# A change to a kernel

A Trainium2 kernel in raw Bass. Each change is traced through the code before it is run; then its result is given, and at the end why.

## The inputs

From the reference program:

~~~python
kernel_name = 'mk_flamingo_gated_d2_seqx_r2_9564f7'
~~~

The reference program's inputs, by name, type and shape:

~~~text
x: float32 [2, 1024, 512]
ctx_512: float32 [2, 2048, 256]
g_xattn: float32 [2]
g_ffn: float32 [2]
L0_xattn_Wk: float32 [512, 512]
L0_xattn_bk: float32 [512]
L0_xattn_Wq: float32 [512, 512]
L0_xattn_bq: float32 [512]
L0_xattn_Wv: float32 [512, 512]
L0_xattn_bv: float32 [512]
L0_xattn_Wck: float32 [256, 512]
L0_xattn_bck: float32 [512]
L0_xattn_Wcq: float32 [512, 512]
L0_xattn_bcq: float32 [512]
L0_xattn_Wcv: float32 [256, 512]
L0_xattn_bcv: float32 [512]
L0_xattn_Wp: float32 [512, 512]
L0_xattn_bp: float32 [512]
L0_ffn_Ws: float32 [512, 8]
L0_ffn_bs: float32 [8]
L0_ffn_W1: float32 [8, 512, 2048]
L0_ffn_b1: float32 [8, 2048]
L0_ffn_W2: float32 [8, 2048, 512]
L0_ffn_b2: float32 [8, 512]
L1_xattn_Wq: float32 [512, 512]
L1_xattn_bq: float32 [512]
L1_xattn_Wk: float32 [256, 512]
L1_xattn_bk: float32 [512]
L1_xattn_Wv: float32 [256, 512]
L1_xattn_bv: float32 [512]
L1_xattn_Wo: float32 [512, 512]
L1_xattn_bo: float32 [512]
L1_ffn_Wr: float32 [512, 8]
L1_ffn_W1: float32 [8, 512, 2048]
L1_ffn_b1: float32 [8, 2048]
L1_ffn_W2: float32 [8, 2048, 512]
L1_ffn_b2: float32 [8, 512]
~~~

## The kernel

This version passes the check below. Parts that the changes do not touch are left out, as marked.

~~~python
from contextlib import ExitStack
import concourse.bass as bass
import numpy as np
from concourse import mybir
F32 = mybir.dt.float32
F32R = mybir.dt.float32r
BF16 = mybir.dt.bfloat16
FP16 = mybir.dt.float16
I32 = mybir.dt.int32
ALU = mybir.AluOpType
ACT = mybir.ActivationFunctionType
AX = mybir.AxisListType
P = 128
B, T, D = 2, 1024, 512
TC, CC = 2048, 256
HEADS, HD = 16, 32
GH = P // HD
NG = HEADS // GH
UNITS = B * NG
BLK = 512
N = B * T
NTILE = N // P
E, F = 8, 2048
FT = F // P
SCALE = float(np.float32(1.0 / np.sqrt(HD)))
EPS = 1e-5
LOW = -1e30
DMA = 16
class Phase:
    def __init__(self, nc, name):
        self.nc, self.name, self.stack, self.sems = nc, name, ExitStack(), []
    def __enter__(self):
        self.stack.__enter__()
        return self
# ... lines 35 to 42 left out
    def sb(self, name, shape, dtype=F32):
        return self.stack.enter_context(self.nc.sbuf_tensor(f"{self.name}_{name}", shape, dtype))
    def ps(self, name, shape=(P, BLK), dtype=F32):
        return self.stack.enter_context(self.nc.psum_tensor(f"{self.name}_{name}", list(shape), dtype))
    def sem(self, name):
        self.sems.append(self.stack.enter_context(self.nc.semaphore(f"{self.name}_{name}")))
        return self.sems[-1]
# ... lines 50 to 63 left out
            def _(sp):
                sp.dma_start(c["gates"][:, 0:2], g_xattn.partition_broadcast(P)).then_inc(loaded, DMA)
                sp.dma_start(c["gates"][:, 2:4], g_ffn.partition_broadcast(P)).then_inc(loaded, DMA)
            @block.gpsimd
            def _(pool):
                pool.memset(zero[:, :], 0.0).then_inc(filled, 1)
                pool.memset(c["onesf"][:, :], 1.0).then_inc(filled, 1)
                pool.memset(c["eps"][:, :], EPS)
                pool.iota(sloti[:, :], pattern=[[1, BLK]], base=0, channel_multiplier=0).then_inc(filled, 1)
                pool.wait_ge(filled, 3)
                pool.affine_select(out=c["ident"][:, :], in_=zero[:, :], compare_op=ALU.not_equal, fill=1.0,
                                   base=0, pattern=[[-1, P]], channel_multiplier=1)
                pool.affine_select(out=tri[:, 0, :], in_=zero[:, :], compare_op=ALU.is_ge, fill=LOW,
                                   base=0, pattern=[[-1, P]], channel_multiplier=1)
                pool.affine_select(out=tri[:, 1, :], in_=zero[:, :], compare_op=ALU.is_ge, fill=LOW,
                                   base=0, pattern=[[1, P]], channel_multiplier=-1)
                pool.affine_select(out=tri[:, 2, :], in_=c["onesf"][:, :], compare_op=ALU.is_gt, fill=0.0,
                                   base=0, pattern=[[1, P]], channel_multiplier=-1).then_inc(made, 1)
            @block.vector
            def _(dve):
                dve.wait_ge(made, 1)
                dve.tensor_copy(c["identr"][:, :], c["ident"][:, :])
                dve.tensor_copy(c["maskq"][:, :], tri[:, 0, :])
                dve.tensor_copy(c["maskk"][:, :], tri[:, 1, :])
                dve.tensor_copy(c["lowerb"][:, :], tri[:, 2, :])
                dve.tensor_copy(c["onesb"][:, :], c["onesf"][:, :])
                dve.tensor_copy(c["slot"][:, :], sloti[:, :]).then_inc(done, 1)
                dve.wait_ge(done, 1)
            @block.scalar
            def _(act):
                act.wait_ge(loaded, 2 * DMA)
                act.activation(c["tanhg"][:, :], c["gates"][:, :], ACT.Tanh).then_inc(ends, 1)
                act.wait_ge(ends, 1)
    return c
def project(nc, name, c, src, tokens, width, norm, rows_out, cols_out):
    C, NT, J = width // P, BLK // P, tokens // BLK
    units = 4 * (len(rows_out) + len(cols_out))
    n_rows = 4 * len(rows_out)
    RING = 4
    PAIRS = B * J // 2
    NORM_AT = 2 if units > 4 else 0
    TURN_AT = max(units // 2, 3)
# ... lines 106 to 131 left out
        before = [sum(stores[q] for q in range(k % RING, k, RING)) for k in range(units)]
# ... lines 133 to 141 left out
            def _(sp):
                for s in range(RING):
                    sp.sem_inc(stored[s], 1)
                for n, (w, bias, _) in enumerate(rows_out + cols_out):
                    if n >= 2:
                        sp.wait_ge(w_low, n - 1)
                    sp.dma_start(raw[:, n % 2, :, :], w.rearrange("(c p) n -> p c n", p=P)).then_inc(raw_in[n % 2], DMA)
                    if n < len(rows_out):
                        with nc.allow_non_contiguous_dma(reason="512 biases, once"):
                            sp.dma_start(br[:, n, :], bias.rearrange("(m p) -> p m", p=P)).then_inc(biases, DMA)
                    else:
                        sp.dma_start(bc[:, n - len(rows_out), :], bias.partition_broadcast(P)).then_inc(biases, DMA)
                with sp.Fori(0, B) as b:
                    with sp.Fori(0, J) as j:
                        i = b * J + j
                        for k in range(units):
                            sp.wait_ge(evacuated, i * units + (RING + k + 1))
                            s = k % RING
                            if k < n_rows:
                                dst = rows_out[k // 4][2]
                                for half, part in ((0, high), (1, lowp)):
                                    sp.dma_start(dst[bass.ds(b * NG + k % 4, 1), :, half, bass.ds(j * BLK, BLK)]
                                                 .rearrange("u p n -> (u p) n"),
                                                 part[:, s, :].bitcast(F32)).then_inc(stored[s], DMA)
                            else:
                                n, t = (k - n_rows) // 4, k % 4
                                dst = cols_out[n][2]
                                sp.dma_start(dst[bass.ds(b * NG, NG), bass.ds(j * BLK + t * P, P), :]
                                             .rearrange("g p f -> p g f"),
                                             vout[:, s, :].rearrange("p (g f) -> p g f", f=P)
                                             ).then_inc(stored[s], DMA)
                for s in range(RING):
                    sp.wait_ge(stored[s], DMA * whole[s] * B * J + 1)
            @block.gpsimd
            def _(pool):
                pool.dma_start(xin[:, :, :], src[0:BLK, :].rearrange("(t p) d -> p t d", p=P)).then_inc(x_in, DMA)
                with pool.Fori(1, B * J) as i:
                    pool.wait_ge(x_used, i)
                    pool.sem_inc(x_asked, 1)
                    pool.dma_start(xin[:, :, :], src[bass.ds(i * BLK, BLK), :].rearrange("(t p) d -> p t d", p=P)
                                   ).then_inc(x_in, DMA)
            @block.tensor
            def _(pe):
                def turn_tokens(i):
                    pe.wait_ge(normed, i + 1)
                    for ch in range(C):
                        pe.wait_ge(xT_ready, i * C + (ch + 1))
                        for t in range(NT):
                            mm = pe.transpose(turn[ch % 2][:, t * P:(t + 1) * P], xn[:, t, ch * P:(ch + 1) * P],
                                              c["ident"][:, :])
                        mm.then_inc(turned, 1)
                def body(i, par, last):
                    pe.wait_ge(xT_ready, i * C + (C + 2))
                    for k in range(units):
                        if k == TURN_AT and not last:
                            turn_tokens(i + 1)
                        if k % 4 == 0:
                            pe.wait_ge(w_low, k // 4 + 1)
                        pe.wait_ge(evacuated, i * units + (k + 1))
                        t = k % 4
                        part = slice(t * P, (t + 1) * P)
                        n = 0
                        for ch in range(C):
                            for w, x in ((wH, xH), (wH, xL), (wL, xH)):
                                w, x = w[k // 4][:, ch, :], x[par][:, ch, :]
                                if k < n_rows:
                                    w = w[:, part]
                                    mm = pe.matmul(bank[k % RING][:, :], w, x, start=n == 0, stop=n == 3 * C - 1)
                                else:
                                    x = x[:, part]
                                    mm = pe.matmul(bank[k % RING][:, :], x, w, start=n == 0, stop=n == 3 * C - 1)
                                n += 1
                        mm.then_inc(product, 1)
                pe.sem_inc(product, 1)
                turn_tokens(0)
                loop(pe, body)
            @block.scalar
            def _(act):
                def deviation(i):
                    if norm:
                        act.wait_ge(var_ready, i + 1)
                        act.activation(std[:, :], mv[:, :, 1], ACT.Sqrt, bias=c["eps"][:, :]).then_inc(std_ready, 1)
                def turned_high(i, par, first=False):
                    for ch in range(C):
                        act.wait_ge(turned, i * C + (ch + 1))
                        if not first and ch == 0:
                            act.wait_ge(product, (i - 1) * units + 1)
                        act.activation(xH[par][:, ch, :], turn[ch % 2][:, :], ACT.Copy).then_inc(x_high, 1)
                def body(i, par, last):
                    for k in range(units):
                        if k == NORM_AT and not last:
                            deviation(i + 1)
                        if k == TURN_AT and not last:
                            turned_high(i + 1, 1 - par)
                        if k >= n_rows:
                            continue
                        act.wait_ge(product, i * units + (k + 2))
                        act.wait_ge(stored[k % RING], i * (DMA * whole[k % RING]) + (DMA * before[k] + 1))
                        act.activation(high[:, k % RING, :], bank[k % RING][:, :], ACT.Identity,
                                       bias=br[:, k // 4, k % 4:k % 4 + 1]).then_inc(split_high, 1)
                deviation(0)
                for n in range(units // 4):
                    act.wait_ge(raw_in[n % 2], DMA * (n // 2 + 1))
                    act.activation(wH[n][:, :, :], raw[:, n % 2, :, :], ACT.Copy).then_inc(w_high, 1)
                    if n == 0:
                        turned_high(0, 0, True)
                act.wait_ge(biases, DMA * (units // 4))
                loop(act, body)
# ... lines 250 to 314 left out
QB = 256
STEP = 2
LEAD = 4
class Unit:
    def __init__(self, keys, causal, q_src, k_src, v_src, y_dst, row):
        self.keys, self.causal, self.row = keys, causal, row
        self.q_src, self.k_src, self.v_src, self.y_dst = q_src, k_src, v_src, y_dst
class Job:
    def __init__(self, unit, u, qb, first):
# ... lines 324 to 327 left out
        else:
            self.blocks = [(kb, 0, False) for kb in range(unit.keys // P)]
        self.steps = len(self.blocks) // STEP
        self.last = first + self.steps - 1
        self.groups = []
        for t in range(QB // P):
            n = (qb * (QB // P) + t + 1) * P if unit.causal else unit.keys
            self.parts = -(-n // BLK)
            for part in range(self.parts):
                cols = min(BLK, n - part * BLK)
                self.groups.append((t, part, cols, unit.causal and part == self.parts - 1))
        whole = [kb for kb, n0, masked in self.blocks if not masked]
        inner = [kb for kb in whole if kb < len(self.blocks) - 3]
        self.pooled = [kb for kb in inner if kb < 2 or kb % 2 == 0] if len(inner) > 2 else []
    def adds(self, step=None):
        below = [kb for kb in self.pooled if step is None or kb < step * STEP]
        return max(0, len(below) - 1)
class Plan:
    def __init__(self, units):
        self.units, self.jobs, n = units, [], 0
        for u, unit in enumerate(units):
            for qb in range(T // QB):
                self.jobs.append(Job(unit, u, qb, n))
                n += self.jobs[-1].steps
        self.steps = n
        self.job_of = [j for j, job in enumerate(self.jobs) for _ in range(job.steps)]
        self.first_of = [min(j.first for j in self.jobs if j.u == u) for u in range(len(units))]
        self.last_of = [max(j.last for j in self.jobs if j.u == u) for u in range(len(units))]
        self.groups = [(j, g) for j, job in enumerate(self.jobs) for g in range(len(job.groups))]
        self.groups_before = [sum(len(x.groups) for x in self.jobs[:j]) for j in range(len(self.jobs) + 1)]
        self.groups_at = {m: [] for m in range(-1, n)}
        due = [self.jobs[j].first - LEAD for j, _ in self.groups]
        done = 0
        while done < len(due) and due[done] <= 0:
            self.groups_at[-1].append(done)
            done += 1
        for m in range(n):
            need, k = 0, 0
            for g in range(done, len(due)):
                k += 1
                if due[g] - m > 24:
                    break
                need = max(need, -(-k // (due[g] - m + 1)))
            now = self.jobs[self.job_of[m]]
            for _ in range(max(need, 1)):
                if done == len(due):
                    break
                j = self.groups[done][0]
                if j > self.job_of[m] + 3 or self.jobs[j].u > now.u + 1:
                    break
                self.groups_at[m].append(done)
                done += 1
        assert done == len(due)
        at = {g: m for m, gs in self.groups_at.items() for g in gs}
        self.max_at = [at[self.groups_before[j + 1] - 1] for j in range(len(self.jobs))]
        self.turn_at = {m: [] for m in range(-1, n)}
        for j, job in enumerate(self.jobs):
            m = self.max_at[j]
            self.turn_at[m + 2 if m >= 0 and m + 2 < n else -1 if m < 0 else m].append(j)
            assert m < 0 or m + 2 < job.first
        self.item, self.turn_item, k = {}, [0] * len(self.jobs), 0
        for j in self.turn_at[-1]:
            self.turn_item[j], k = k, k + 1
        for m in range(n):
            for i in range(3):
                self.item[m, i], k = k, k + 1
            for j in self.turn_at[m]:
                self.turn_item[j], k = k, k + 1
            self.item[m, 3], k = k, k + 1
        self.items = k
        self.unit_max_at = [max(self.max_at[j] for j, x in enumerate(self.jobs) if x.u == u) for u in range(len(units))]
        self.unit_groups = [max(self.groups_before[j + 1] for j, x in enumerate(self.jobs) if x.u == u)
                            for u in range(len(units))]
    def adds(self, m):
        done = sum(x.adds() for x in self.jobs if x.last < m)
        return done + sum(x.adds(m - x.first) for x in self.jobs if x.first < m <= x.last)
    def ends(self, m):
        j = self.job_of[m]
        return j if self.jobs[j].last == m else None
def attention(nc, name, c, units):
    plan = Plan(units)
    jobs, N_STEPS, N_JOBS = plan.jobs, plan.steps, len(plan.jobs)
    KEYS = max(u.keys for u in units)
    RING, SC, DEEP, BUFS = 3, 3, 4, 2
    ROWS = GH * QB // P
    with Phase(nc, name) as ph:
        KS = [ph.sb(f"keys{b}", [P, GH, KEYS], F32R) for b in range(BUFS)]
        QS = [ph.sb(f"queries{b}", [P, GH, T], F32R) for b in range(BUFS)]
        VS = [ph.sb(f"values{b}", [P, KEYS // P, P]) for b in range(BUFS)]
        KN = [ph.sb(f"keysn{b}", [P, KEYS], F32R) for b in range(BUFS)]
        QN = [ph.sb(f"queriesn{b}", [P, T], F32R) for b in range(BUFS)]
        probs = ph.sb("probs", [P, RING, STEP, GH, QB])
        psums = ph.sb("psums", [P, 2, GH, QB])
        parts = [ph.sb(f"parts{d}", [P, GH, QB // P, KEYS // BLK]) for d in range(DEEP)]
        top = ph.sb("top", [P, 2, ROWS])
        topT = ph.sb("topT", [ROWS, 2, P], F32R)
        both = [ph.sb(f"both{d}", [P, 2, QB]) for d in range(DEEP)]
        den = [ph.sb(f"den{d}", [P, GH * QB // P]) for d in range(DEEP)]
        inv = [ph.sb(f"inv{d}", [P, GH * QB // P]) for d in range(DEEP)]
        over = [ph.sb(f"over{d}", [P, QB]) for d in range(DEEP)]
        y = [ph.sb(f"y{d}", [P, QB]) for d in range(DEEP)]
        rows = [nc.dram_tensor(f"{name}_rows{d}", (GH, QB), F32).ap() for d in range(DEEP)]
        sc = ph.ps("sc", (P, SC, BLK))
        mx = ph.ps("mx", (P, GH, BLK))
        acc = ph.ps("acc", (P, 2, QB))
        (scored, exped, valued, max_ready, max_read, top_ready, job_done, drained, inverted, normed, added,
         ones_set) = (ph.sem(x) for x in ("scored", "exped", "valued", "max_ready", "max_read", "top_ready",
                                          "job_done", "drained", "inverted", "normed", "added", "ones_set"))
        flat_in = [ph.sem(f"flat_in{b}") for b in range(BUFS)]
        stack_in = [ph.sem(f"stack_in{b}") for b in range(BUFS)]
        row_set, den_in, inv_out, over_in, y_out = ([ph.sem(f"{x}{d}") for d in range(DEEP)] for x in
                                                    ("row_set", "den_in", "inv_out", "over_in", "y_out"))
        FLAT, STACK, ROW = 2, 10, QB // P
        def load_flat(sp, u, piece):
            unit, b = units[u], u % BUFS
            if piece == 0:
                sp.dma_start(KN[b][:, 0:unit.keys].bitcast(F32), unit.k_src[unit.row, :, 0, :]).then_inc(flat_in[b], DMA)
            else:
                sp.dma_start(QN[b][:, :].bitcast(F32), unit.q_src[unit.row, :, 0, :]).then_inc(flat_in[b], DMA)
        def load_stack(sp, u, piece):
            unit, b = units[u], u % BUFS
            row, t = piece % 3, unit.keys // P // 4
            if piece < 3:
                half = (0, 1, 0)[row]
                sp.dma_start(KS[b][row * HD:(row + 1) * HD, :, 0:unit.keys].bitcast(F32),
                             unit.k_src[unit.row, :, half, :].rearrange("(h d) n -> d h n", d=HD)
                             ).then_inc(stack_in[b], DMA)
            elif piece < 6:
                half = (0, 0, 1)[row]
                sp.dma_start(QS[b][row * HD:(row + 1) * HD, :, :].bitcast(F32),
                             unit.q_src[unit.row, :, half, :].rearrange("(h d) n -> d h n", d=HD)
                             ).then_inc(stack_in[b], DMA)
            else:
                k0 = (piece - 6) * t
                sp.dma_start(VS[b][:, k0:k0 + t, :],
                             unit.v_src[unit.row, k0 * P:(k0 + t) * P, :].rearrange("(t p) f -> p t f", p=P)
                             ).then_inc(stack_in[b], DMA)
        with nc.Block() as block:
            @block.sync
            def _(sp):
                def set_row(j):
                    job = jobs[j]
                    sp.wait_ge(exped, plan.turn_item[j] + 1)
                    if job.u >= BUFS:
                        sp.wait_ge(valued, plan.last_of[job.u - BUFS] + 1)
                    q0 = job.qb * QB
                    for t in range(QB // P):
                        sp.dma_start(QS[job.u % BUFS][3 * HD:3 * HD + 1, :, q0 + t * P:q0 + (t + 1) * P].bitcast(F32),
                                     topT[t * GH:(t + 1) * GH, j % 2, :].bitcast(F32)
                                     ).then_inc(row_set[j % DEEP], DMA)
                def take_den(j):
                    d = j % DEEP
                    sp.wait_ge(drained, j + 1)
                    sp.dma_start(den[d][:, :], both[d][0:P:HD, 1, :]).then_inc(den_in[d], DMA)
                def put_inv(j):
                    d = j % DEEP
                    sp.wait_ge(inverted, j + 1)
                    sp.dma_start(rows[d].rearrange("h (r q) -> (h r) q", r=HD), inv[d][:, :]).then_inc(inv_out[d], DMA)
                def take_over(j):
                    d = j % DEEP
                    sp.wait_ge(inv_out[d], DMA * (j // DEEP + 1))
                    for h in range(GH):
                        sp.dma_start(over[d][h * HD:(h + 1) * HD, :], rows[d][h, :].partition_broadcast(HD)
                                     ).then_inc(over_in[d], DMA)
                def store(j):
                    d, job = j % DEEP, jobs[j]
                    sp.wait_ge(normed, j + 1)
                    sp.dma_start(job.unit.y_dst[job.unit.row, :, job.qb * QB:(job.qb + 1) * QB], y[d][:, :]
                                 ).then_inc(y_out[d], DMA)
                for piece in range(FLAT):
                    load_flat(sp, 0, piece)
                for piece in range(STACK):
                    load_stack(sp, 0, piece)
                for piece in range(FLAT):
                    load_flat(sp, 1, piece)
                for j in plan.turn_at[-1]:
                    set_row(j)
                for piece in range(STACK):
                    load_stack(sp, 1, piece)
                for m in range(N_STEPS + 8):
                    for back, move in ((2, take_den), (3, put_inv), (4, take_over), (7, store)):
                        if 0 <= m - back < N_STEPS and plan.ends(m - back) is not None:
                            move(plan.ends(m - back))
                    for j in plan.turn_at.get(m, ()):
                        set_row(j)
                    for u in range(len(units) - BUFS):
                        piece = m - max(plan.unit_max_at[u], 0) - 1
                        if 0 <= piece < FLAT:
                            sp.wait_ge(max_ready, plan.unit_groups[u])
                            load_flat(sp, u + BUFS, piece)
                        for piece in range(2 * (m - plan.last_of[u] - 1), 2 * (m - plan.last_of[u])):
                            if 0 <= piece < STACK:
                                sp.wait_ge(valued, plan.last_of[u] + 1)
                                load_stack(sp, u + BUFS, piece)
                for d in range(DEEP):
                    sp.wait_ge(y_out[d], DMA * len(range(d, N_JOBS, DEEP)))
            @block.gpsimd
            def _(pool):
                for b in range(BUFS):
                    pool.memset(KS[b][3 * HD:3 * HD + 1, :, :].bitcast(F32), 1.0).then_inc(ones_set, 1)
                def normalize(j):
                    d = j % DEEP
                    pool.wait_ge(over_in[d], GH * DMA * (j // DEEP + 1))
                    if j >= DEEP:
                        pool.wait_ge(y_out[d], DMA * (j // DEEP))
                    pool.tensor_tensor(y[d][:, :], both[d][:, 0, :], over[d][:, :], ALU.mult).then_inc(normed, 1)
                for m in range(N_STEPS + 8):
                    if 0 <= m - 6 < N_STEPS and plan.ends(m - 6) is not None:
                        normalize(plan.ends(m - 6))
                    if m >= N_STEPS:
                        continue
                    j = plan.job_of[m]
                    job, s = jobs[j], m - jobs[j].first
                    here = [kb for kb in job.pooled if kb // STEP == s]
                    k = plan.adds(m)
                    ps = psums[:, j % 2, :, :]
                    for kb in here:
                        at = probs[:, m % RING, kb % STEP, :, :]
                        if kb == job.pooled[0]:
                            continue
                        pool.wait_ge(exped, plan.item[m, 2 * (kb % STEP) + 1] + 1)
                        if kb == job.pooled[1]:
                            if j >= 2:
                                pool.wait_ge(job_done, j - 1)
                            pool.tensor_tensor(ps, probs[:, m % RING, 0, :, :], at, ALU.add).then_inc(added, 1)
                        else:
                            pool.wait_ge(added, k)
                            pool.tensor_tensor(ps, ps, at, ALU.add).then_inc(added, 1)
                        k += 1
            @block.tensor
            def _(pe):
                def maxima(k):
                    j, g = plan.groups[k]
                    job, (t, part, cols, masked) = jobs[j], jobs[j].groups[g]
                    b = job.u % BUFS
                    if job.qb == 0 and g == 0:
                        pe.wait_ge(flat_in[b], FLAT * DMA * (job.u // BUFS + 1))
                    if k:
                        pe.wait_ge(max_read, k)
                    q0 = (job.qb * (QB // P) + t) * P
                    for h in range(GH):
                        rows_h = slice(h * HD, (h + 1) * HD)
                        mm = pe.matmul(mx[:, h, 0:cols], QN[b][rows_h, q0:q0 + P],
                                       KN[b][rows_h, part * BLK:part * BLK + cols], start=True, stop=True)
                    if masked:
                        for h in range(GH):
                            mm = pe.matmul(mx[:, h, cols - P:cols], c["identr"][:, :], c["maskq"][:, :],
                                           start=False, stop=True, skip_group_check=True)
                    mm.then_inc(max_ready, 1)
                def turn(j):
                    item = plan.turn_item[j]
                    pe.wait_ge(top_ready, j + 1)
                    if item >= SC:
                        pe.wait_ge(exped, item - SC + 1)
                    pe.transpose(sc[0:ROWS, item % SC, 0:P], top[:, j % 2, :], c["ident"][:, :]).then_inc(scored, 1)
                def scores(m, i):
                    j, item = plan.job_of[m], plan.item[m, i]
                    job = jobs[j]
                    b = job.u % BUFS
                    if m == job.first and i == 0:
                        if job.qb == 0:
                            pe.wait_ge(stack_in[b], STACK * DMA * (job.u // BUFS + 1))
                        pe.wait_ge(row_set[j % DEEP], ROW * DMA * (j // DEEP + 1))
                    if item >= SC:
                        pe.wait_ge(exped, item - SC + 1)
                    kb, n0, masked = job.blocks[(m - job.first) * STEP + i // 2]
                    for half in range(2):
                        h = 2 * (i % 2) + half
                        out = sc[:, item % SC, half * QB:(half + 1) * QB]
                        mm = pe.matmul(out[:, n0:], KS[b][0:3 * HD + 1, h, kb * P:(kb + 1) * P],
                                       QS[b][0:3 * HD + 1, h, job.qb * QB + n0:(job.qb + 1) * QB], start=True, stop=True)
                        if masked:
                            mm = pe.matmul(out[:, n0:n0 + P], c["identr"][:, :], c["maskk"][:, :],
                                           start=False, stop=True, skip_group_check=True)
                    mm.then_inc(scored, 1)
                def values(m):
                    j = plan.job_of[m]
                    job = jobs[j]
                    b = job.u % BUFS
                    pe.wait_ge(exped, plan.item[m, 3] + 1)
                    if m == job.first and j:
                        pe.wait_ge(drained, j)
                    here = job.blocks[(m - job.first) * STEP:(m - job.first + 1) * STEP]
                    for i, (kb, n0, _) in enumerate(here):
                        for h in range(GH):
                            mm = pe.matmul(acc[h * HD:(h + 1) * HD, 0, n0:], VS[b][:, kb, h * HD:(h + 1) * HD],
                                           probs[:, m % RING, i, h, n0:], start=kb == 0,
                                           stop=kb == len(job.blocks) - 1, skip_group_check=True)
                    for i, (kb, n0, _) in enumerate(here):
                        if kb in job.pooled:
                            continue
                        for h in range(GH):
                            mm = pe.matmul(acc[h * HD:(h + 1) * HD, 1, n0:], c["onesf"][:, 0:HD],
                                           probs[:, m % RING, i, h, n0:], start=False, stop=False,
                                           skip_group_check=True)
                    mm.then_inc(valued, 1)
                    if m == job.last:
                        if job.pooled:
                            pe.wait_ge(added, plan.adds(m + 1))
                            for h in range(GH):
                                mm = pe.matmul(acc[h * HD:(h + 1) * HD, 1, :], c["onesf"][:, 0:HD],
                                               psums[:, j % 2, h, :], start=False, stop=True, skip_group_check=True)
                            mm.then_inc(job_done, 1)
                        else:
                            pe.wait_ge(valued, m + 1)
                            pe.sem_inc(job_done, 1)
                pe.wait_ge(ones_set, BUFS)
                for k in plan.groups_at[-1]:
                    maxima(k)
                for j in plan.turn_at[-1]:
                    turn(j)
                for m in range(N_STEPS + 1):
                    if m < N_STEPS:
                        scores(m, 0)
                        scores(m, 1)
                        for k in plan.groups_at[m]:
                            maxima(k)
                        scores(m, 2)
                    if m:
                        values(m - 1)
                    if m < N_STEPS:
                        for j in plan.turn_at[m]:
                            turn(j)
                        scores(m, 3)
            @block.scalar
            def _(act):
                def turned(j):
                    item = plan.turn_item[j]
                    act.wait_ge(scored, item + 1)
                    if j >= 2:
                        act.wait_ge(row_set[(j - 2) % DEEP], ROW * DMA * ((j - 2) // DEEP + 1))
                    act.activation(topT[:, j % 2, :], sc[0:ROWS, item % SC, 0:P], ACT.Copy, scale=-1.0
                                   ).then_inc(exped, 1)
                def exponent(m, i):
                    job, item = jobs[plan.job_of[m]], plan.item[m, i]
                    _, n0, _ = job.blocks[(m - job.first) * STEP + i // 2]
                    if m >= RING and i == 0:
                        act.wait_ge(valued, m - RING + 1)
                        if plan.adds(m - RING + 1):
                            act.wait_ge(added, plan.adds(m - RING + 1))
                    act.wait_ge(scored, item + 1)
                    heads = slice(2 * (i % 2), 2 * (i % 2) + 2)
                    act.activation(probs[:, m % RING, i // 2, heads, n0:],
                                   sc[:, item % SC, :].rearrange("p (h q) -> p h q", q=QB)[:, :, n0:],
                                   ACT.Exp, scale=SCALE).then_inc(exped, 1)
                def drain(j):
                    d = j % DEEP
                    act.wait_ge(job_done, j + 1)
                    if j >= DEEP:
                        act.wait_ge(normed, j - DEEP + 1)
                    act.activation(both[d][:, :, :], acc[:, :, :], ACT.Copy).then_inc(drained, 1)
                for j in plan.turn_at[-1]:
                    turned(j)
                for m in range(N_STEPS + 1):
                    if m < N_STEPS:
                        for i in range(3):
                            exponent(m, i)
                    if m and plan.ends(m - 1) is not None:
                        drain(plan.ends(m - 1))
                    if m < N_STEPS:
                        for j in plan.turn_at[m]:
                            turned(j)
                        exponent(m, 3)
            @block.vector
            def _(dve):
                def reduce(k):
                    j, g = plan.groups[k]
                    t, part, cols, _ = jobs[j].groups[g]
                    dve.wait_ge(max_ready, k + 1)
                    dve.tensor_reduce(parts[j % DEEP][:, :, t, part], mx[:, :, 0:cols], AX.X, ALU.max
                                      ).then_inc(max_read, 1)
                    if g == len(jobs[j].groups) - 1:
                        dve.wait_ge(max_read, k + 1)
                        if j >= 2:
                            dve.wait_ge(exped, plan.turn_item[j - 2] + 1)
                        dve.tensor_reduce(top[:, j % 2, :].rearrange("p (t h) -> p h t", h=GH),
                                          parts[j % DEEP][:, :, :, 0:jobs[j].parts], AX.X, ALU.max
                                          ).then_inc(top_ready, 1)
                def invert(j):
                    d = j % DEEP
                    dve.wait_ge(den_in[d], DMA * (j // DEEP + 1))
                    if j >= DEEP:
                        dve.wait_ge(inv_out[d], DMA * (j // DEEP))
                    dve.reciprocal(inv[d][:, :], den[d][:, :]).then_inc(inverted, 1)
                for k in plan.groups_at[-1]:
                    reduce(k)
                for m in range(N_STEPS + 3):
                    if m < N_STEPS:
                        for k in plan.groups_at[m]:
                            reduce(k)
                    if 0 <= m - 2 < N_STEPS and plan.ends(m - 2) is not None:
                        invert(plan.ends(m - 2))
def out_stage(nc, name, c, yT, w_out, b_out, gate, res, dst, xn_dst, w_router, b_router, logits):
    C, NT, J = D // P, BLK // P, T // BLK
    with Phase(nc, name) as ph:
        wo = ph.sb("wo", [P, C, D])
        bo = ph.sb("bo", [P, D])
        wr = ph.sb("wr", [P, C, E])
        br = ph.sb("br", [P, E])
        yin = [ph.sb(f"yin{n}", [P, C, BLK]) for n in range(len(yT))]
        yt = ph.sb("yt", [P, C, BLK]) if len(yT) > 1 else yin[0]
        y_ready = ph.sem("y_ready")
        xres = ph.sb("xres", [P, NT, D])
        xnew = ph.sb("xnew", [P, NT, D])
        tmp = ph.sb("tmp", [P, NT, D])
        xn = ph.sb("xn", [P, NT, D])
        xT = ph.sb("xT", [P, C, BLK])
        stats = ph.sb("stats", [P, NT, 6])
        mv = ph.sb("mv", [P, NT, 2])
        std = ph.sb("std", [P, NT])
        rstd = ph.sb("rstd", [P, NT])
        bank = [ph.ps(f"bank{n}") for n in range(4)]
        turn = [ph.ps(f"turn{n}") for n in range(2)]
        lg = ph.ps("lg", (P, NT, E))
        (weights, y_in, res_in, used, product, sum_ready, stats_ready, var_ready, std_ready, rstd_ready, xn_ready,
         turned, xT_ready, routed, copied, x_stored, xn_stored, cleared) = (
            ph.sem(x) for x in ("weights", "y_in", "res_in", "used", "product", "sum_ready", "stats_ready",
                                "var_ready", "std_ready", "rstd_ready", "xn_ready", "turned", "xT_ready", "routed",
                                "copied", "x_stored", "xn_stored", "cleared"))
        banks_read = ph.sem("banks_read")
        n_weights = 4 if b_router is not None else 3
        BLOCKS = B * J
        with nc.Block() as block:
            @block.sync
            def _(sp):
                sp.dma_start(wo[:, :, :], w_out.rearrange("(c p) n -> p c n", p=P)).then_inc(weights, DMA)
                sp.dma_start(bo[:, :], b_out.partition_broadcast(P)).then_inc(weights, DMA)
                sp.dma_start(wr[:, :, :], w_router.rearrange("(c p) n -> p c n", p=P)).then_inc(weights, DMA)
                if b_router is not None:
                    sp.dma_start(br[:, :], b_router.partition_broadcast(P)).then_inc(weights, DMA)
                def rows(tensor, i):
                    return tensor[i * BLK:(i + 1) * BLK, :].rearrange("(t p) d -> p t d", p=P)
                for i in range(BLOCKS + 1):
                    if i < BLOCKS:
                        if i > 0:
                            if len(yT) > 1:
                                sp.wait_ge(y_ready, i)
                            else:
                                sp.wait_ge(product, i * NT)
                        for tile, y in zip(yin, yT):
                            sp.dma_start(tile[:, :, :], y[i // J * NG:(i // J + 1) * NG, :,
                                                          i % J * BLK:(i % J + 1) * BLK]
                                         .rearrange("g p n -> p g n")).then_inc(y_in, DMA)
                        if i > 0:
                            sp.wait_ge(sum_ready, i)
                        sp.dma_start(xres[:, :, :], rows(res, i)).then_inc(res_in, DMA)
                    if i > 0:
                        sp.wait_ge(sum_ready, i)
                        sp.dma_start(rows(dst, i - 1), xnew[:, :, :]).then_inc(x_stored, DMA)
                        sp.wait_ge(xn_ready, i)
                        sp.dma_start(rows(xn_dst, i - 1), xn[:, :, :]).then_inc(xn_stored, DMA)
                sp.wait_ge(x_stored, DMA * BLOCKS)
                sp.wait_ge(xn_stored, DMA * BLOCKS)
            @block.tensor
            def _(pe):
                pe.wait_ge(weights, DMA * n_weights)
                def products(i, first=False):
                    if len(yT) > 1:
                        pe.wait_ge(y_ready, i + 1)
                    else:
                        pe.wait_ge(y_in, i * DMA + DMA)
                    if not first:
                        pe.wait_ge(banks_read, i)
                    for t in range(NT):
                        for ch in range(C):
                            mm = pe.matmul(bank[t][:, :], yt[:, ch, t * P:(t + 1) * P], wo[:, ch, :],
                                           start=ch == 0, stop=ch == C - 1)
                        mm.then_inc(product, 1)
                def scores(i):
                    pe.wait_ge(xn_ready, i)
                    for ch in range(C):
                        pe.wait_ge(xT_ready, i * C - C + ch + 1)
                        for t in range(NT):
                            mm = pe.transpose(turn[ch % 2][:, t * P:(t + 1) * P], xn[:, t, ch * P:(ch + 1) * P],
                                              c["ident"][:, :])
                        mm.then_inc(turned, 1)
                    pe.wait_ge(xT_ready, i * C + 2)
                    pe.wait_ge(copied, i)
                    for t in range(NT):
                        for ch in range(C):
                            mm = pe.matmul(lg[:, t, :], xT[:, ch, t * P:(t + 1) * P], wr[:, ch, :],
                                           start=ch == 0, stop=ch == C - 1)
                    mm.then_inc(routed, 1)
                products(0, True)
                with pe.Fori(1, BLOCKS) as i:
                    products(i)
                    scores(i)
                scores(BLOCKS)
            @block.scalar
            def _(act):
                with act.Fori(0, BLOCKS) as i:
                    act.wait_ge(var_ready, i + 1)
                    act.activation(std[:, :], mv[:, :, 1], ACT.Sqrt, bias=c["eps"][:, :]).then_inc(std_ready, 1)
            @block.vector
            def _(dve):
                dve.sem_inc(xT_ready, 2)
                dve.sem_inc(copied, 1)
                if b_router is None:
                    dve.memset(br[:, :], 0.0).then_inc(cleared, 1)
                    dve.wait_ge(cleared, 1)
                dve.wait_ge(weights, DMA * n_weights)
                def add_heads(i, first=False):
                    if len(yT) > 1:
                        dve.wait_ge(y_in, i * (len(yT) * DMA) + len(yT) * DMA)
                        if not first:
                            dve.wait_ge(product, i * NT)
                        dve.tensor_tensor(yt[:, :, :], yin[0][:, :, :], yin[1][:, :, :], ALU.add
                                          ).then_inc(y_ready, 1)
# ... lines 836 to 886 left out
def route(nc, name, c, logits, k, gate, index, weight):
    ST = k // P
    NV = 5
    ROUNDS = 15
# ... lines 891 to 917 left out
        def over_tokens(tile):
            return tile.unsqueeze(1).to_broadcast([P, NTILE, E])
        def over_experts(tile):
            return tile.unsqueeze(2).to_broadcast([P, NTILE, E])
        with nc.Block() as block:
            @block.gpsimd
            def _(pool):
                pool.iota(digit[:, :, :], pattern=[[1, 4], [0, E]], base=0, channel_multiplier=0)
                pool.iota(tok[:, 0, :], pattern=[[0, NTILE]], base=0, channel_multiplier=1)
                pool.iota(tok[:, 1, :], pattern=[[1, NTILE]], base=0, channel_multiplier=0).then_inc(numbered, 1)
            @block.scalar
            def _(act):
                act.wait_ge(max_off, 1)
                act.activation(prob[:, :, :], rest[:, :, :], ACT.Exp).then_inc(expd, 1)
            @block.tensor
            def _(pe):
                for n in range(ROUNDS):
                    pe.wait_ge(counted, n + 1)
                    for t in range(NTILE):
                        mm = pe.matmul(tot[:, :, :], c["onesb"][:, :], above[:, :, t, :],
                                       start=t == 0, stop=t == NTILE - 1)
                    mm.then_inc(summed, 1)
                pe.wait_ge(counted, ROUNDS + 1)
                pe.matmul(tot[:, 0, :], c["onesb"][:, :], count[:, 0, :], start=True, stop=True).then_inc(summed, 1)
                for n in range(2):
                    pe.wait_ge(counted, ROUNDS + 2 + n)
                    pe.matmul(pre[:, :, :], c["lowerb"][:, :], maskb[:, :, :], start=True, stop=True)
                    pe.matmul(col[:, :, :], c["onesb"][:, :], maskb[:, :, :], start=True, stop=True
                              ).then_inc(summed, 1)
                for e in range(E):
                    pe.wait_ge(hot_ready, e + 1)
                    for st in range(ST):
                        for t in range(NTILE):
                            mm = pe.matmul(lists[:, e, st, :], hot[:, e % 2, t, st * P:(st + 1) * P],
                                           rec[:, t, e, :], start=t == 0, stop=t == NTILE - 1)
                    mm.then_inc(hot_used, 1)
# ... lines 954 to 956 left out
                def link(op):
                    links[0] += 1
                    op.then_inc(chain, 1)
                    dve.wait_ge(chain, links[0])
# ... lines 961 to 1033 left out
def experts(nc, name, c, xn, acc, index, weight, k, w1, b1, w2, b2, gelu):
    ST, C = k // P, D // P
    UP = 2 if ST > 2 else 4
    PART = 4
    HALF = FT // PART
    CHUNKS = 2 * HALF
    RING, GF = 4, 2 * BLK // k
    AHEAD = RING - 1
    TURNS = {HALF + 1: range(0, C // 2), HALF + 2: range(C // 2, C)}
# ... lines 1043 to 1070 left out
        def each(eng, body):
            with eng.Fori(0, E - 1) as e:
                body(e, False)
            body(E - 1, True)
        def ahead(e, m, last):
            if m + AHEAD < CHUNKS:
                return e, m + AHEAD
            return (None, None) if last else (e + 1, m + AHEAD - CHUNKS)
        with nc.Block() as block:
            @block.sync
            def _(sp):
                sp.dma_start(b1n, b1.rearrange("e (t p) -> (e t) p", p=P)).then_inc(b1_in, DMA)
                with sp.Fori(0, E) as e:
                    for m in range(CHUNKS):
                        sp.wait_ge(low_made, e * CHUNKS + (m + 1))
                        at = raw[:, m % RING, :].rearrange("p (t n) -> p t n", n=BLK)
                        if m < HALF:
                            sp.dma_start(at, w1[bass.ds(e, 1), :, m * BLK:(m + 1) * BLK]
                                         .rearrange("e (t p) n -> p (e t) n", p=P)).then_inc(raw_in[m % RING], DMA)
                        else:
                            n = (m - HALF) * PART * P
                            sp.dma_start(at, w2[bass.ds(e, 1), n:n + PART * P, :]
                                         .rearrange("e (t p) n -> p (e t) n", p=P)).then_inc(raw_in[m % RING], DMA)
                        if m == HALF + 1:
                            sp.wait_ge(down_read, e * ST + ST)
                            sp.dma_start(b2b[:, :], b2[bass.ds(e, 1), :].rearrange("e n -> (e n)")
                                         .partition_broadcast(P)).then_inc(b2_in, DMA)
            @block.gpsimd
            def _(pool):
                pool.sem_inc(added, 1)
                def gather(e, first=False):
                    if not first:
                        pool.wait_ge(turned, e * C)
                    pool.wait_ge(idx_ready, e + 1)
                    pool.sem_inc(asked, 1)
                    for st in range(ST):
                        pool.indirect_dma_start(xg[:, st, :], None, xn,
                                                bass.IndirectOffsetOnAxis(ap=idx[:, st:st + 1], axis=0),
                                                compute_op=ALU.bypass).then_inc(gathered, DMA)
                def body(e, last):
                    if not last:
                        gather(e + 1)
                    for st in range(ST):
                        pool.wait_ge(y_ready, e * ST + (st + 1))
                        pool.sem_inc(asked, 1)
                        pool.indirect_dma_start(acc, bass.IndirectOffsetOnAxis(ap=idx_out[:, st:st + 1], axis=0),
                                                yo[:, st, :], None, compute_op=ALU.add).then_inc(scattered, DMA)
                        pool.wait_ge(scattered, e * (ST * DMA) + (st + 1) * DMA)
                        pool.sem_inc(added, 1)
                gather(0, True)
                each(pool, body)
            @block.tensor
            def _(pe):
                def turn_tokens(e, chs=range(C)):
                    pe.wait_ge(gathered, e * (ST * DMA) + ST * DMA)
                    for ch in chs:
                        pe.wait_ge(xT_ready, e * C + (ch + 1))
                        for st in range(ST):
                            mm = pe.transpose(turn[ch % 2][:, st * P:(st + 1) * P], xg[:, st, ch * P:(ch + 1) * P],
                                              c["ident"][:, :])
                        mm.then_inc(turned, 1)
                def body(e, last):
                    pe.wait_ge(xT_ready, e * C + (C + 2))
                    for m in range(CHUNKS):
                        pe.wait_ge(low_made, e * CHUNKS + (m + 1 + RING))
                        high, low = wH[:, m % RING, :], wL[:, m % RING, :]
                        if m < HALF:
                            for f in range(PART):
                                ft = m * PART + f
                                pe.wait_ge(gelued, e * FT + (ft + 1))
                                n = 0
                                for ch in range(C):
                                    cols = slice(ch * BLK + f * P, ch * BLK + (f + 1) * P)
                                    for w, x in ((high, xH), (high, xL), (low, xH)):
                                        mm = pe.matmul(up[ft % UP][:, 0:k], w[:, cols], x[:, ch, :],
                                                       start=n == 0, stop=n == 3 * C - 1)
                                        n += 1
                                mm.then_inc(raised, 1)
                            continue
                        if m in TURNS and not last:
                            turn_tokens(e + 1, TURNS[m])
                        pe.wait_ge(h_ready, e * FT + ((m - HALF + 1) * PART + GF))
                        for st in range(ST):
                            if m == HALF:
                                pe.wait_ge(down_read, e * ST + (st + 1))
                            for f in range(PART):
                                ft = (m - HALF) * PART + f
                                cols = slice(f * BLK, (f + 1) * BLK)
                                for n, (h, w) in enumerate(((hH, high), (hH, low), (hL, high))):
                                    mm = pe.matmul(down[st][:, :], h[:, ft, st * P:(st + 1) * P], w[:, cols],
                                                   start=ft == 0 and n == 0, stop=ft == FT - 1 and n == 2)
                            if m == CHUNKS - 1:
                                mm.then_inc(summed, 1)
                        if m < CHUNKS - 1:
                            mm.then_inc(lowered, 1)
                pe.wait_ge(b1_in, DMA)
                pe.transpose(up[0][:, 0:P], b1n, c["ident"][:, :]).then_inc(b1_turned, 1)
                turn_tokens(0)
                pe.wait_ge(b1_ready, 1)
                each(pe, body)
            @block.scalar
            def _(act):
                act.sem_inc(gelued, UP)
                act.sem_inc(lowered, HALF - 1)
                act.sem_inc(summed, 1)
                def split_high(e, m):
                    act.wait_ge(raw_in[m % RING], e * (CHUNKS // RING * DMA) + (m // RING + 1) * DMA)
                    if m >= RING:
                        act.wait_ge(raised, e * FT + (m - RING + 1) * PART)
                    elif m < HALF - 1:
                        act.wait_ge(lowered, e * (HALF - 1) + (m + 1))
                    else:
                        act.wait_ge(summed, e * ST + 1)
                    act.activation(wH[:, m % RING, :], raw[:, m % RING, :], ACT.Copy).then_inc(high_made, 1)
                def turned_high(e, chs=range(C), first=False):
                    for ch in chs:
                        act.wait_ge(turned, e * C + (ch + 1))
                        if ch == 0 and not first:
                            act.wait_ge(raised, e * FT)
                        act.activation(xH[:, ch, :], turn[ch % 2][:, 0:k], ACT.Copy).then_inc(x_high, 1)
                def body(e, last):
                    for m in range(CHUNKS):
                        if m in TURNS and not last:
                            turned_high(e + 1, TURNS[m])
                        split = ahead(e, m, last)
                        if split[0] is not None:
                            split_high(*split)
                        for ft in range(m * PART, (m + 1) * PART) if m < HALF else ():
                            act.wait_ge(raised, e * FT + (ft + 1))
                            act.wait_ge(h_ready, e * FT + (ft + 1))
                            for out in (hf[:, ft % GF, :], hH[:, ft, :]):
                                op = act.activation(out, up[ft % UP][:, 0:k], gelu,
                                                    bias=b1T[:, bass.ds(e * FT + ft, 1)])
                            op.then_inc(gelued, 1)
                for m in range(AHEAD):
                    split_high(0, m)
                turned_high(0, first=True)
                act.wait_ge(b1_ready, 1)
                each(act, body)
# ... lines 1210 to 1220 left out
                def split_low(e, m):
                    dve.wait_ge(high_made, e * CHUNKS + (m + 1))
                    dve.tensor_tensor(wL[:, m % RING, :], raw[:, m % RING, :], wH[:, m % RING, :].bitcast(F32),
                                      ALU.subtract).then_inc(low_made, 1)
# ... lines 1225 to 1264 left out
def program(nc, x, ctx_512, g_xattn, g_ffn, L0_xattn_Wk, L0_xattn_bk, L0_xattn_Wq, L0_xattn_bq, L0_xattn_Wv,
# ... lines 1266 to 1272 left out
    def scratch(name, *shape):
        return nc.dram_tensor(name, shape, F32).ap()
# ... lines 1275 to 1308 left out
INPUTS = ['x', 'ctx_512', 'g_xattn', 'g_ffn', 'L0_xattn_Wk', 'L0_xattn_bk', 'L0_xattn_Wq', 'L0_xattn_bq',
# ... lines 1310 to 1314 left out
def kernel(**inputs):
# ... lines 1316 to 1321 left out
    for name in INPUTS:
        a = _np.ascontiguousarray(inputs[name])
        arrays[f"in_{name}_dram"] = a
        args.append(nc.dram_tensor(f"in_{name}_dram", a.shape, _mybir.dt.from_np(a.dtype),
                                   kind="ExternalInput").ap())
    args.append(nc.dram_tensor("out_0_dram", (B, T, D), _mybir.dt.float32, kind="ExternalOutput").ap())
# ... lines 1328 to 1331 left out
~~~

## The check

Each version is built for the chip and then run in the instruction-level simulator with its race detector on. The run must end, and the outputs must be finite and agree with the reference within bounds. A version can fail by a data race, a semaphore race, a deadlock, NaN or inf, wrong values, a read of memory that it has not written, or a refusal by the build. The simulator fills memory that was never written with NaN and refuses most reads of bytes that still belong to an earlier tile. The race detector takes semaphore waits and drains, with what follows from them, as order. Queue order serves between TensorE's matmuls and transposes, except in the row-tile case below; on another engine it does not order a compute instruction's write after an earlier compute instruction's read, whatever the distance. It also counts as data races, when nothing orders them, two engines on one PSUM bank and 32-partition quadrant, reads included; two matmuls from different row tiles of one tiling mode into one bank and quadrant; and two Pool instructions in which different Q7 cores both read or both write the same 16 partitions, the cores being counted from each operand's start partition. A wait on an engine's compute instruction covers its earlier compute instructions. Most reads of SBUF or PSUM bytes last written under another tensor's name are refused, padding included.

## Change 1, to the kernel above

~~~diff
--- before.py
+++ after.py
@@ -525,6 +525,7 @@
             def _(pool):
                 for b in range(BUFS):
                     pool.memset(KS[b][3 * HD:3 * HD + 1, :, :].bitcast(F32), 1.0).then_inc(ones_set, 1)
+                pool.wait_ge(ones_set, BUFS)
                 def normalize(j):
                     d = j % DEEP
                     pool.wait_ge(over_in[d], GH * DMA * (j // DEEP + 1))
@@ -586,6 +587,7 @@
                     b = job.u % BUFS
                     if m == job.first and i == 0:
                         if job.qb == 0:
+                            pe.wait_ge(ones_set, min(job.u + 1, BUFS))
                             pe.wait_ge(stack_in[b], STACK * DMA * (job.u // BUFS + 1))
                         pe.wait_ge(row_set[j % DEEP], ROW * DMA * (j // DEEP + 1))
                     if item >= SC:
@@ -631,7 +633,6 @@
                         else:
                             pe.wait_ge(valued, m + 1)
                             pe.sem_inc(job_done, 1)
-                pe.wait_ge(ones_set, BUFS)
                 for k in plan.groups_at[-1]:
                     maxima(k)
                 for j in plan.turn_at[-1]:
~~~

### Trace

1. The hunks in order.
 - Hunk 1 adds `pool.wait_ge(ones_set, BUFS)` on Pool after its two memsets of `KS[b][96:97, :, :]`, b = 0, 1.
 - Hunk 2 adds `pe.wait_ge(ones_set, min(job.u + 1, BUFS))` in `scores`, at a unit's first score (`m == job.first`, `i == 0`, `qb == 0`), before the `stack_in` wait.
 - Hunk 3 removes PE's `pe.wait_ge(ones_set, BUFS)`, which stood before the first `maxima`. No buffer, bank, shape or index changes.

2. Increments of `ones_set`: only `pool.memset(KS[b][3 * HD:3 * HD + 1, ...]).then_inc(ones_set, 1)`, twice. The count goes 0, 1 (KS[0] row 96 filled), 2 (KS[1] row 96 filled). The largest value waited for is BUFS = 2, so every wait is reachable. Neither memset waits on anything, so the Pool wait cannot stand in a cycle, and PE's waits depend only on Pool's memsets.

3. Which PE instructions lost cover? From the old wait to the first `scores` stand `maxima(k)` for `groups_at[-1]` and `turn(j)` for `turn_at[-1]`. `maxima` reads `QN[b][rows_h, ...]` and `KN[b][rows_h, ...]`, guarded by `flat_in[b]` at FLAT * DMA = 32, plus `identr` and `maskq`. It writes `mx`. `turn` reads `top` after `top_ready` and writes `sc`. Neither touches KS, so the removed wait guarded none of their operands.

4. First trip of `scores`: m = 0, u = 0, b = 0, i = 0. The wait is for min(1, 2) = 1, which is the KS[0] memset. The matmul reads `KS[0][0:97, h, 0:128]`; rows 0 to 95 come from `stack_in[0]` at 10 * 16 = 160, row 96 from the memset. Later steps of units on KS[0] follow this wait in PE's program.

5. Unit 1: at its first job the wait is for min(2, 2) = 2, the KS[1] memset, and the read is of `KS[1]`. Could PE read KS[1] before that? Jobs are built unit by unit from qb = 0, and `scores` takes b from `job.u % BUFS`, so the first KS[1] read is exactly `jobs[j].u == 1`, qb 0, i 0. A middle unit, u = 2, waits for 2, already met, and the last unit likewise. Closed by the index `min(job.u + 1, BUFS)`.

6. Does row 96 survive reuse? `load_stack` for u + 2 writes `KS[b][row * HD:(row + 1) * HD]` with row 0, 1, 2, so partitions 0 to 95 only. Row 96 keeps 1.0 over all KEYS columns, and `unit.keys` never exceeds KEYS. Nor do those DMAs overlap the memsets.

7. Can the value 1 be met by the wrong increment? Both increments come from one engine. The Trainium skill's TensorE page gives Pool as a strict FIFO, and the GPSIMD page says that an instruction completes only when all eight cores have signalled. Both memsets start at partition 96 and cover one partition, so they fall to the same core. The check also lets a wait on an engine's compute instruction cover its earlier compute instructions. Value 1 therefore names KS[0]'s memset, and value 2 covers both. No semaphore race.

8. The removed wait also gave Pool an indirect order: memset, PE, ACT `exped`, then Pool's `tensor_tensor`. Does this matter? The check counts Q7 cores from each operand's start. The memset's operand starts at 96, so its first core serves 96 to 111, whereas `tensor_tensor` on `psums` or `y` starts at 0 and its seventh core serves those partitions. Both write them, and consecutive Pool instructions are no barrier between cores, as the GPSIMD page warns. With unit 1 covered only from its first score on PE, the chain from the KS[1] memset to unit 0's Pool work would be missing. The new `pool.wait_ge(ones_set, BUFS)` stands directly before any such instruction and supplies the order.

9. The end of the phase: `__exit__`, which may clear the semaphores, is left out. The last PE wait that can still be outstanding, for 2, is met at unit 1's first job inside the block; later ones are already satisfied, and Pool has waited for 2 itself. `load_flat(sp, 1, piece)` shows that at least two units exist. No increment trails unobserved.

10. PSUM: PE may issue `maxima(0)` into `mx` earlier, but DVE still reads after `max_ready`, and `sc` is still held by `exped` waits. Engine pairs on a bank keep their order.

11. Nothing is left open. The riskiest access is the Pool writes to partitions 96 to 111 after the KS[1] memset, closed by `pool.wait_ge(ones_set, BUFS)`; next is the first KS[0] read behind value 1, closed by the order of the memsets. The forecast is a pass.

Verdict before the run: it passes the check (chance of passing: 94 in 100).

### Result

The version passed the check. It also gave the right result on a Trainium2 chip.

## Why change 1 passed

A near version failed with a data race:

~~~text
RaceCondition: Serialization hazard (Pool instruction with Q7 core 0 writing SBUF partitions 96-111 then Pool instruction with Q7 core 6 writing SBUF partitions 96-111): the earlier instruction is Pool instruction #27 and engine Pool is only synchronized with Pool instructions through #26 when the current instruction issues; two Q7 cores both reading, or both writing, the same 16 SBUF partitions at the same time can corrupt data and hang the Pool engine (seen on trn2 hardware). Make the Pool engine wait for the earlier instruction's completion before it issues the current one.
Earlier instruction:
[cut]
~~~

From that version to this one:

~~~diff
--- before.py
+++ after.py
@@ -526,4 +526,5 @@
                 for b in range(BUFS):
                     pool.memset(KS[b][3 * HD:3 * HD + 1, :, :].bitcast(F32), 1.0).then_inc(ones_set, 1)
+                pool.wait_ge(ones_set, BUFS)
                 def normalize(j):
                     d = j % DEEP
~~~

The weakest place was Pool's own stream. The memset `pool.memset(KS[b][3 * HD:3 * HD + 1, :, :].bitcast(F32), 1.0)` starts at partition 96, so, counted from the operand's start, Q7 core 0 writes partitions 96-111. The `tensor_tensor` calls on `psums` and `y` start at partition 0, so core 6 writes the same 16 partitions. The message states the rule: two cores both writing the same 16 partitions need a completion wait between the instructions. The skill's GPSIMD page adds that consecutive Pool instructions are no barrier between cores.

In the kernel before the change, PE waited for `ones_set` at BUFS before any matmul, and Pool's later waits on `exped` carried that order back. Waiting for only `min(job.u + 1, BUFS)` leaves the KS[1] memset outside that chain during unit 0. The near version lacked `pool.wait_ge(ones_set, BUFS)`, and its message reports Pool synchronized only through #26 while #27 was open. #27 is likely the KS[1] memset, and the later one likely the first `tensor_tensor` on `psums` or `y`; the message cuts off before naming them. The added wait closes this directly.

PE's reads hold too: value 1 covers KS[0], value 2 is awaited before KS[1] is first read, and `load_stack` writes only partitions 0 to 95 of `KS`.

The trace in hindsight. Step 8 decided it: it found the lost indirect order, the core overlap on partitions 96 to 111, and the line that replaces it.

In step 7 the order of the two memsets rests on both increments coming from one engine, and the check lets a wait on a compute instruction cover that engine's earlier compute instructions. Its conclusion stands. 

Step 9 names `__exit__`, which is left out; the pass settles that doubt for the simulator, and the chip gave the right result in its own run.

To carry over. When a PE wait on a Pool memset is moved or weakened, check whether it also ordered that memset before later Pool instructions whose operands start at another partition. If different Q7 cores both read or both write the same 16 partitions and no other chain of waits leads back to Pool, Pool needs a wait on the memset's completion or an explicit drain of its own.
